# A change to a kernel

A Trainium2 kernel in Tile. Each change is traced through the code before it is run; then its result is given, and at the end why.

## The inputs

From the reference program:

~~~python
kernel_name = 'mk_adaln_d1_jaxref_r4_48d38d'
~~~

The reference program's inputs, by name, type and shape:

~~~text
L0_attn_x: float32 [4, 1024, 256]
L0_attn_w_qkv: float32 [768, 256]
L0_attn_b_qkv: float32 [768]
L0_attn_w_o: float32 [256, 256]
L0_attn_b_o: float32 [256]
L0_ffn_gate_weight: float32 [32, 256]
L0_ffn_e_score_correction_bias: float32 [32]
L0_ffn_experts_gate_up: float32 [32, 256, 256]
L0_ffn_experts_down: float32 [32, 256, 128]
L0_ffn_shared_gate_w: float32 [256, 256]
L0_ffn_shared_up_w: float32 [256, 256]
L0_ffn_shared_down_w: float32 [256, 256]
L0_c: float32 [4, 256]
L0_wmod: float32 [256, 1536]
~~~

## The kernel

This version passes the check below. Parts that the changes do not touch are left out, as marked.

~~~python
from contextlib import ExitStack
import concourse.bass as bass
import concourse.tile as tile
from concourse import mybir
from concourse.masks import make_identity
from concourse._compat import with_exitstack
F32 = mybir.dt.float32
I32 = mybir.dt.int32
AF = mybir.ActivationFunctionType
ALU = mybir.AluOpType
AX = mybir.AxisListType
P = 128
B, S, D = 4, 1024, 256
H, HD = 16, 16
NG = H // 4
VD = HD + 1
VW = H * VD + 15
VW += VW % 2
NT = B * S // P
TB = S // P
KK = D // P
E, I, TOP_K, N_GROUP, TOPK_GROUP = 32, 128, 6, 8, 4
GS = E // N_GROUP
GROUPS = ((0, 1, 2), (3,))
ROUTE_SCALE = 2.5
EPS = 1e-5
NBLK = [-(-(len(bs) * S * TOP_K + E * (P - 1)) // (4 * P)) * 4 for bs in GROUPS]
LOWEST = -3.0e38
TAKEN = 3.0e38
@with_exitstack
def kernel_body(
    ctx: ExitStack,
    tc: tile.TileContext,
    x: bass.AP,
    cT: bass.AP,
    wmod: bass.AP,
    wqT: bass.AP,
    wkT: bass.AP,
# ... lines 39 to 51 left out
):
    nc = tc.nc
    const = ctx.enter_context(tc.tile_pool(name="const", bufs=1))
    psum = ExitStack()
    ps1 = psum.enter_context(tc.tile_pool(name="ps1", bufs=7, space=bass.MemoryType.PSUM))
    ps2 = psum.enter_context(tc.tile_pool(name="ps2", bufs=1, space=bass.MemoryType.PSUM))
    def bank(name):
        return ps1.tile([P, 512], F32, tag="bank", name=name)
    x_sb = const.tile([P, NT, D], F32, name="x_sb")
# ... lines 61 to 63 left out
    ident = const.tile([P, P], F32, name="ident")
    make_identity(nc, ident)
    nhalf = const.tile([P, TB], F32, name="nhalf")
    nc.gpsimd.memset(nhalf, -0.5)
    sa = const.tile([P, KK, B], F32, name="sa")
    ca1 = const.tile([P, KK, B], F32, name="ca1")
    dram = ctx.enter_context(tc.tile_pool(name="dram", bufs=2, space=bass.MemoryType.DRAM))
    mod_rows = dram.tile([B, 4, D], F32, name="mod_rows", bufs=1)
    def run(*steps):
        steps = list(steps)
        while steps:
            for s in list(steps):
                if next(s, s) is s:
                    steps.remove(s)
    def chain(*parts):
        for p in parts:
            yield from p
    lnp = ctx.enter_context(tc.tile_pool(name="lnp", bufs=2))
    fr1 = ctx.enter_context(tc.tile_pool(name="fr1", bufs=1))
    fr2 = ctx.enter_context(tc.tile_pool(name="fr2", bufs=2))
    fr3 = ctx.enter_context(tc.tile_pool(name="fr3", bufs=3))
    fr4 = ctx.enter_context(tc.tile_pool(name="fr4", bufs=B))
    attn = ExitStack()
    wp = attn.enter_context(tc.tile_pool(name="wp", bufs=1))
    wq_sb = wp.tile([P, KK, D], F32, name="wq_sb")
    wk_sb = wp.tile([P, KK, D], F32, name="wk_sb")
    wv_sb = wp.tile([P, KK, VW], F32, name="wv_sb")
    wo_sb = wp.tile([P, KK, D], F32, name="wo_sb")
    bq_sb = wp.tile([P, KK], F32, name="bq_sb")
    bk_sb = wp.tile([P, KK], F32, name="bk_sb")
    bv_sb = wp.tile([P, VW], F32, name="bv_sb")
    bo_sb = wp.tile([P, D], F32, name="bo_sb")
    ga = wp.tile([P, B, D], F32, name="ga")
    with tc.tile_pool(name="setup", bufs=1) as sp:
        cT_sb = sp.tile([P, KK, B], F32, name="cT_sb")
        wmod_sb = sp.tile([P, KK, 6 * D], F32, name="wmod_sb")
        nc.scalar.dma_start(out=cT_sb, in_=cT)
        nc.scalar.dma_start(out=wmod_sb, in_=wmod)
        for dst, src in (
            (wq_sb, wqT), (wk_sb, wkT), (wv_sb, wvT), (bq_sb, bq), (bk_sb, bk),
            (bv_sb, bv.partition_broadcast(P)),
            (wo_sb, woT), (bo_sb, bo.partition_broadcast(P)),
        ):
# ... lines 107 to 111 left out
        sc = sp.tile([P, KK, B], F32, name="sc")
# ... lines 113 to 129 left out
        rows = sp.tile([B, 4, D], F32, name="rows")
# ... lines 131 to 142 left out
        for part in (0, 3):
            row = rows[:, part, :]
            sgn = sp.tile([B, D], F32, name=f"sgn_{part}", tag="sgn")
            nc.vector.tensor_scalar(sgn, row, 0.0, 2.0, ALU.is_ge, ALU.mult)
            neg = sp.tile([B, D], F32, name=f"neg_{part}", tag="neg")
            nc.vector.tensor_scalar(neg, row, -1.0, 0.25, ALU.mult, ALU.max)
            nc.vector.tensor_max(row, row, neg)
            nc.vector.scalar_tensor_tensor(row, sgn, -1.0, row, ALU.add, ALU.mult)
        nc.sync.dma_start(out=mod_rows[:, :, :], in_=rows)
        nc.sync.dma_start(out=ga, in_=mod_rows[:, 0, :].partition_broadcast(P))
    def statistics_steps(b, name, res):
        st = lnp.tile([P, TB, 6], F32, name=f"st_{name}_{b}", tag="st")
        mv = lnp.tile([P, TB, 2], F32, name=f"mv_{name}_{b}", tag="mv")
        for t in range(TB):
            nc.vector.bn_stats(st[:, t, :], x_sb[:, b * TB + t, :])
            nc.vector.bn_aggr(mv[:, t, :], st[:, t, :])
            if t % 2:
                yield
        ve = lnp.tile([P, TB], F32, name=f"ve_{name}_{b}", tag="ve")
        rstd = lnp.tile([P, TB], F32, name=f"rstd_{name}_{b}", tag="rstd")
        nc.vector.tensor_scalar(ve, mv[:, :, 1], EPS, None, ALU.add)
        nc.gpsimd.tensor_tensor(rstd, ve, nhalf, ALU.pow)
        res.extend((mv, rstd))
    def layernorm_T(b, scale1, shift, dst):
        res = []
        yield from statistics_steps(b, "a", res)
        mv, rstd = res
        yield
        for half in range(2):
            xn = fr2.tile([P, 4, D], F32, name=f"xn_{b}_{half}", tag="turn")
            for i in range(4):
                t = half * 4 + i
                nc.vector.tensor_scalar(
                    xn[:, i, :], x_sb[:, b * TB + t, :],
                    mv[:, t, 0:1], rstd[:, t : t + 1], ALU.subtract, ALU.mult,
                )
                if i % 2:
                    yield
            for kk in range(KK):
                pt = bank(f"pt_{b}_{half}_{kk}")
                for i in range(4):
                    nc.tensor.transpose(
                        pt[:, i * P : (i + 1) * P], xn[:, i, kk * P : (kk + 1) * P], ident
                    )
                nc.vector.tensor_scalar(
                    dst[:, kk, half * 512 : (half + 1) * 512], pt,
                    scale1[:, kk, b : b + 1], shift[:, kk, b : b + 1], ALU.mult, ALU.add,
                )
                yield
    gate_sb = fr1.tile([P, KK, E], F32, name="gate_sb")
    eb_sb = fr1.tile([P, E], F32, name="eb_sb")
    nc.scalar.dma_start(out=gate_sb, in_=gateT)
    nc.scalar.dma_start(out=eb_sb, in_=ebias.partition_broadcast(P))
    ones = fr1.tile([P, P], F32, name="ones")
    nc.gpsimd.memset(ones, 1.0)
    before = fr1.tile([P, P], F32, name="before")
    nc.gpsimd.affine_select(
        before, ones, pattern=[[1, P]], compare_op=ALU.is_gt, fill=0.0, base=0,
        channel_multiplier=-1,
    )
    upto = fr1.tile([P, P], F32, name="upto")
    nc.gpsimd.affine_select(
        upto, ones, pattern=[[1, P]], compare_op=ALU.is_ge, fill=0.0, base=0,
        channel_multiplier=-1,
    )
    going = fr1.tile([P, E * TB], F32, name="going")
    nc.gpsimd.memset(going, 1.0)
    nc.gpsimd.memset(going.rearrange("p (e t) -> p e t", t=TB)[:, :, 0:1], 0.0)
    thresholds = fr1.tile([E, NT], F32, name="thresholds")
    blocks = fr1.tile([E, max(NBLK)], F32, name="blocks")
    nc.gpsimd.iota(
        thresholds, pattern=[[P, NT]], base=0, channel_multiplier=0,
        allow_small_or_imprecise_dtypes=True,
    )
    nc.gpsimd.iota(
        blocks, pattern=[[1, max(NBLK)]], base=0, channel_multiplier=0,
        allow_small_or_imprecise_dtypes=True,
    )
    zero = fr1.tile([P, D], F32, name="zero")
    nc.gpsimd.memset(zero, 0.0)
    xds = [
        dram.tile([n * P, D], F32, name=f"xd_{i}", bufs=1) for i, n in enumerate(NBLK)
    ]
    def clear_steps():
        for xd, n in zip(xds, NBLK):
            rows = xd.rearrange("(n p r) d -> n p r d", p=P, r=8)
            for i in range(n // 8):
                nc.sync.dma_start(out=rows[i], in_=zero.unsqueeze(1).to_broadcast([P, 8, D]))
                yield
    h2s, h2ds, chosens, combs, ranks, carries, counts = ({} for _ in range(7))
    places, weights, numbers, scatters = ({} for _ in range(4))
    def temp(b, slot, a, c):
        t = fr1.tile([P, TB * (E + 8)], F32, name=f"temp_{b}_{slot}", tag=f"temp{slot}")
        return t[:, : a * c].rearrange("p (a c) -> p a c", c=c)
    def small(name, *shape, dtype=F32):
        return fr1.tile(list(shape), dtype, name=name, tag=name.rsplit("_", 1)[0])
    def front_steps(b):
        mods = small(f"mods_{b}", P, 2, D)
        nc.sync.dma_start(out=mods, in_=mod_rows[b, 1:3, :].partition_broadcast(P))
        res = []
        yield from statistics_steps(b, "f", res)
        mv, rstd = res
        yield
        h2 = h2s[b] = fr2.tile([P, TB, D], F32, name=f"h2_{b}", tag="h2")
        for t in range(TB):
            h = h2[:, t, :]
            nc.vector.tensor_scalar(
                h, x_sb[:, b * TB + t, :], mv[:, t, 0:1], rstd[:, t : t + 1],
                ALU.subtract, ALU.mult,
            )
            nc.gpsimd.tensor_mul(h, h, mods[:, 1, :])
            nc.gpsimd.tensor_add(h, h, mods[:, 0, :])
            yield
        for _ in range(3):
            yield
        h2d = h2ds[b] = dram.tile([S, D], F32, name=f"h2d_{b}", bufs=1)
        nc.sync.dma_start(out=h2d.rearrange("(t p) d -> p t d", p=P), in_=h2)
        logits = temp(b, 0, TB, E)
        for half in range(2):
            h2T = fr2.tile([P, KK, 512], F32, name=f"h2T_{b}_{half}", tag="turn")
# ... lines 263 to 330 left out
        chosen = chosens[b] = fr3.tile([P, E, TB], F32, name=f"chosen_{b}", tag="chosen")
        chosen_t = chosen.rearrange("p e t -> p t e")
        nc.vector.tensor_scalar(chosen_t, mrep[:, :, :E], TAKEN, None, ALU.is_ge)
        comb = combs[b] = fr3.tile([P, TB, E], F32, name=f"comb_{b}", tag="comb")
# ... lines 335 to 349 left out
        earlier = temp(b, 2, 1, E * TB)[:, 0, :]
# ... lines 351 to 355 left out
        first = b == GROUPS[0][0] or b == GROUPS[1][0]
        rank = ranks[b] = fr3.tile([P, E, TB], F32, name=f"rank_{b}", tag="rank")
# ... lines 358 to 370 left out
        carry = carries[b] = fr3.tile([P, E], F32, name=f"carry_{b}", tag="carry")
        count = counts[b] = fr3.tile([E, 1], F32, name=f"count_{b}", tag="count")
        if first:
            nc.vector.tensor_copy(carry, pc[:, :E])
            nc.vector.tensor_copy(count, pc[:E, E : E + 1])
        else:
            nc.vector.tensor_add(carry, carries[b - 1], pc[:, :E])
            nc.vector.tensor_add(count, counts[b - 1], pc[:E, E : E + 1])
        yield
    def place_steps(gi):
        bs, nblk = GROUPS[gi], NBLK[gi]
        nt = len(bs) * TB
        above = small(f"above_{gi}", E, NT)[:, :nt]
        nc.vector.tensor_scalar(above, thresholds[:, :nt], counts[bs[-1]], None, ALU.is_lt)
        need = small(f"need_{gi}", E, P)
        nc.vector.tensor_reduce(need[:, 0:1], above, AX.X, ALU.add)
        nc.vector.tensor_scalar(need, ones[:E, :], need[:, 0:1], None, ALU.mult)
        yield
        pb = bank(f"pb_{gi}")
        nc.tensor.matmul(pb[:, :E], need, before[:E, :E], start=True, stop=True)
        nc.tensor.matmul(pb[:E, E : E + 1], upto[:E, :E], need[:, 0:1], start=True, stop=True)
        base = small(f"base_{gi}", P, E)
        nc.vector.tensor_scalar(base, pb[:, :E], float(P), 1.0, ALU.mult, ALU.add)
        end = small(f"end_{gi}", E, 1)
        nc.vector.tensor_copy(end, pb[:E, E : E + 1])
        past = small(f"past_{gi}", E, max(NBLK))[:, :nblk]
        nc.vector.tensor_scalar(past, blocks[:, :nblk], end, None, ALU.is_ge)
        yield
        pe = bank(f"pe_{gi}")
        nc.tensor.matmul(pe[0:1, :nblk], ones[:E, 0:1], past, start=True, stop=True)
        number = numbers[gi] = fr1.tile([1, nblk], I32, name=f"number_{gi}")
        nc.vector.tensor_scalar(
            number, pe[0:1, :nblk], float(E - 1), float(2 * I), ALU.min, ALU.mult
        )
        yield
        for b in bs[::-1]:
            place = temp(b, 1, E, TB)
            nc.vector.tensor_add(
                place, ranks[b], base.unsqueeze(2).to_broadcast([P, E, TB])
            )
            nc.vector.tensor_mul(place, place, chosens[b])
            p8 = small(f"p8_{b}", P, TB, 8)
            yield
            for t in range(TB):
                nc.vector.max(p8[:, t, :], place[:, :, t])
                if t % 4 == 3:
                    yield
            pi = places[b] = fr4.tile([P, TB, 8], I32, name=f"pi_{b}", tag="pi")
            nc.vector.tensor_scalar(pi, p8, -1.0, 0.0, ALU.add, ALU.max)
            wk = weights[b] = fr4.tile([P, TB, 8], F32, name=f"wk_{b}", tag="wk")
            for k in range(TOP_K):
                is_k = temp(b, 2, TB, E)
                nc.vector.tensor_tensor(
                    is_k, place.rearrange("p e t -> p t e"),
                    p8[:, :, k : k + 1].to_broadcast([P, TB, E]), ALU.is_equal,
                )
                nc.vector.tensor_mul(is_k, is_k, combs[b])
                nc.vector.tensor_reduce(wk[:, :, k], is_k, AX.X, ALU.add)
                yield
    def scatter_steps(gi):
        scatters[gi] = []
        bs = GROUPS[gi][1:] + GROUPS[gi][:1]
        for n, b in enumerate(bs):
            for t in range(TB):
                if t == 1 and n == 1:
                    c = bs[n + 1]
                    h2s[c] = fr2.tile([P, TB, D], F32, name=f"h2_again_{c}", tag="h2")
                    nc.sync.dma_start(
                        out=h2s[c], in_=h2ds[c].rearrange("(t p) d -> p t d", p=P)
                    )
                for k in range(TOP_K):
                    i = nc.gpsimd.indirect_dma_start(
                        out=xds[gi][:, :],
                        out_offset=bass.IndirectOffsetOnAxis(
                            ap=places[b][:, t, k : k + 1], axis=0
                        ),
                        in_=h2s[b][:, t, :], in_offset=None,
                    )
                    scatters[gi].append(i.ins)
                    tc.declare_no_dep(i.ins, group=f"scatter_{gi}", reason="rows of their own")
                    tc.add_to_no_dep_group(f"scatter_{gi}", i.ins)
                    if k % 2:
                        yield
    ap1 = attn.enter_context(tc.tile_pool(name="ap1", bufs=1))
    ap2 = attn.enter_context(tc.tile_pool(name="ap2", bufs=2))
    ap3 = attn.enter_context(tc.tile_pool(name="ap3", bufs=3))
    qTs, kTs, mxs = [], [], []
    for i in range(3):
        qTs.append(wp.tile([P, S], F32, name=f"qT_{i}"))
        kTs.append(wp.tile([P, S], F32, name=f"kT_{i}"))
        nc.gpsimd.memset(kTs[i], 1.0)
    for i in range(2):
        mxs.append(wp.tile([P, TB, P], F32, name=f"mx_{i}"))
        nc.gpsimd.memset(mxs[i], 0.0)
    NU = B * NG
    NQ = 4 * TB
    hT, v_sb, qcs, kcs, parts, pTs, pos, ovs, ocs, rds = ({} for _ in range(10))
    def hT_steps(b):
        hT[b] = ap1.tile([P, KK, S], F32, name=f"hT_{b}", tag="hT")
        yield from layernorm_T(b, ca1, sa, hT[b])
    def v_step(b, i):
        t, cols = i // 2, slice(i % 2 * VW // 2, (i % 2 + 1) * VW // 2)
        if i == 0:
            v_sb[b] = ap2.tile([P, TB, VW], F32, name=f"v_{b}", tag="v")
        pv = bank(f"pv_{b}_{i}")
        for kk in range(KK):
            nc.tensor.matmul(
                pv[:, : VW // 2], hT[b][:, kk, t * P : (t + 1) * P], wv_sb[:, kk, cols],
                start=(kk == 0), stop=(kk == KK - 1),
            )
        nc.vector.tensor_add(v_sb[b][:, t, cols], pv[:, : VW // 2], bv_sb[:, cols])
    def project(n, i):
        b, hg = divmod(n, NG)
        ch = hg // 2
        if i == 0:
            qcs[n] = ap1.tile([P, S], F32, name=f"qc_{n}", tag="qc")
            kcs[n] = ap1.tile([P, S], F32, name=f"kc_{n}", tag="kc")
        w, cols = (wq_sb, wk_sb)[i // 4], slice(i % 4 * 256, (i % 4 + 1) * 256)
        pq = bank(f"pq_{n}_{i}")
        for kk in range(KK):
            nc.tensor.matmul(
                pq[:, :256], w[:, kk, ch * P : (ch + 1) * P], hT[b][:, kk, cols],
                start=(kk == 0), stop=(kk == KK - 1),
            )
        if w is wq_sb:
            q_v = qcs[n].rearrange("p (j c a) -> p j c a", j=4, c=4)
            nc.scalar.activation(
                q_v[:, :, :, i % 4 * 16 : (i % 4 + 1) * 16],
                pq[:, :256].rearrange("p (a c j) -> p j c a", c=4, j=4),
                AF.Identity, bias=bq_sb[:, ch : ch + 1],
            )
        else:
            nc.scalar.activation(
                kcs[n][:, cols], pq[:, :256], AF.Identity, bias=bk_sb[:, ch : ch + 1]
            )
    def spread(n):
        nc.gpsimd.memset(qTs[n % 3], 0.0)
        for src, dst in ((qcs[n - n % 2], qTs[n % 3]), (kcs[n - n % 2], kTs[n % 3])):
            for g in range(4):
                r0 = (n % 2 * 4 + g) * HD
                nc.sync.dma_start(out=dst[32 * g : 32 * g + HD, :], in_=src[r0 : r0 + HD, :])
    def maxima(n, m):
        if m == 0:
            parts[n] = ap2.tile([P, 2, TB, 4], F32, name=f"part_{n}", tag="part")
# ... lines 515 to 524 left out
    def take_off_maxima(n, half):
        mx, part, qT = mxs[n % 2], parts[n], qTs[n % 3]
        tiles = slice(4 * half, 4 * half + 4)
        nc.vector.tensor_max(
            mx[:, tiles, :].rearrange("p i (g r) -> p i g r", r=32)[:, :, :, HD],
            part[:, 0, tiles, :], part[:, 1, tiles, :],
        )
        pmx = bank(f"pmx_{n}_{half}")
        for i in range(4):
            nc.tensor.transpose(pmx[:, i * P : (i + 1) * P], mx[:, half * 4 + i, :], ident)
        cols = slice(half * 512, (half + 1) * 512)
        nc.vector.tensor_sub(qT[:, cols], qT[:, cols], pmx)
    def exponentials(n, m):
        half, kc, pr = m // 16, m // 2 % TB, 1 - m % 2
        if m % 2 == 0:
            pTs[n, half, kc] = ap3.tile([P, 4, 512], F32, name=f"pT_{n}_{half}_{kc}", tag="pT")
# ... lines 541 to 549 left out
    def values(n, half, kc):
        b, hg = divmod(n, NG)
        if kc == 0:
            pos[n, half] = ps2.tile([P, 512], F32, name=f"po_{n}_{half}", tag="po")
        for g in range(4):
            v0 = (hg * 4 + g) * VD
            nc.tensor.matmul(
                pos[n, half][32 * g : 32 * g + 32, :],
                v_sb[b][:, kc, v0 : v0 + 32], pTs[n, half, kc][:, g, :],
                start=(kc == 0), stop=(kc == TB - 1),
            )
    def take_values(n, half):
        if half == 0:
            ovs[n] = ap2.tile([P, 2, 512], F32, name=f"ov_{n}", tag="ov")
        nc.vector.tensor_copy(ovs[n][:, half, :], pos[n, half])
    def gather(n):
        sums = ap2.tile([64, 64], F32, name=f"sums_{n}", tag="sums")
        sums_v = sums.rearrange("(r g) a -> g r a", g=4)
        for g in range(4):
            nc.sync.dma_start(
                out=sums_v[g],
                in_=ovs[n][32 * g + HD : 32 * g + VD, :, :].rearrange(
                    "o i (r a) -> o (i r) a", a=64
                ),
            )
        od = dram.tile([2, 8, HD, 4, 64], F32, name=f"od_{n}", tag="od")
        for g in range(4):
            nc.sync.dma_start(
                out=od[:, :, :, g, :].rearrange("k r d a -> d (k r) a"),
                in_=ovs[n][32 * g : 32 * g + HD, :, :].rearrange("d i (r a) -> d (i r) a", a=64),
            )
        ocs[n] = ap2.tile([P, 2, 4, 64], F32, name=f"oc_{n}", tag="oc")
        nc.sync.dma_start(
            out=ocs[n].rearrange("p k g a -> p k (g a)"),
            in_=od.rearrange("k r d g a -> (r d) k (g a)"),
        )
        nc.vector.reciprocal(sums, sums)
        inv = dram.tile([2, 8, 4, 64], F32, name=f"inv_{n}", tag="inv")
        nc.sync.dma_start(out=inv.rearrange("k r g a -> (k r g) a"), in_=sums)
        rds[n] = ap1.tile([P, 2, 4, 64], F32, name=f"rd_{n}", tag="rd")
        for r in range(8):
            nc.sync.dma_start(
                out=rds[n][r * HD : (r + 1) * HD, :, :, :].rearrange("d k g a -> d k (g a)"),
                in_=inv[:, r, :, :].rearrange("k g a -> k (g a)").partition_broadcast(HD),
            )
    def beside(n):
        return nc.gpsimd if n < NU - 4 else nc.vector
    def normalize(n):
        beside(n).tensor_mul(
            ocs[n].rearrange("p k g a -> p (k g a)"), ocs[n].rearrange("p k g a -> p (k g a)"),
            rds[n].rearrange("p k g a -> p (k g a)"),
        )
    def project_out(n, i):
        b, hg = divmod(n, NG)
        pp = bank(f"pp_{n}_{i}")
        for k in range(2):
            nc.tensor.matmul(
                pp[:, :D],
                ocs[n][:, k, 2 * i : 2 * i + 2, :].rearrange("p g a -> p (g a)"),
                wo_sb[:, k, :],
                start=(k == 0), stop=(k == 1),
            )
        tmp = ap2.tile([P, D], F32, name=f"tmp_{n}_{i}", tag="tmp")
        nc.vector.tensor_add(tmp, pp[:, :D], bo_sb)
        xs = x_sb[:, b * TB + 2 * hg + i, :]
        beside(n).tensor_mul(tmp, tmp, ga[:, b, :])
        beside(n).tensor_add(xs, xs, tmp)
    jobs = {}
    def at(quad, fn, *args):
        jobs.setdefault(quad, []).append(lambda: fn(*args))
    for b in range(B):
        q = NQ * NG * b
        if b > 0:
            steps = hT_steps(b)
# ... lines 624 to 638 left out
    for n in range(NU):
# ... lines 640 to 643 left out
        last = q + 2 * NQ
        at(last, take_values, n, 1)
        at(last, gather, n)
        at(last + 9, normalize, n)
        for i in range(2):
            at(last + 21 + 2 * i, project_out, n, i)
    clear = clear_steps()
    for k in range(sum(NBLK) // 8):
        at(10 + 7 * k, lambda: next(clear, None))
    fronts = {b: front_steps(b) for b in range(B)}
    last = chain(fronts[2], place_steps(0), scatter_steps(0))
    for b in range(2):
        for k in range(4 * NQ):
            at(NQ * (NG * b + 5) + 25 + k, lambda s=fronts[b]: next(s, None))
    for k in range(NQ * (NU + 1) - NQ * (NG * 2 + 5) - 25):
        for _ in range(2):
            at(NQ * (NG * 2 + 5) + 25 + k, lambda: next(last, None))
    run(hT_steps(0))
    for i in range(8):
        project(0, i)
    spread(0)
    for quad in range(max(jobs) + 1):
        n, m = divmod(quad, NQ)
        if n < NU:
            maxima(n, m)
        n, m = divmod(quad - NQ, NQ)
        if 0 <= n < NU:
            exponentials(n, m)
        n, m = divmod(quad - NQ - 2, NQ)
        if 0 <= n < NU and m % 2 == 0:
            values(n, m // 16, m // 2 % TB)
        for job in jobs.get(quad, ()):
            job()
    run(last)
    attn.close()
    psum.close()
    ps1 = ctx.enter_context(tc.tile_pool(name="ps1f", bufs=8, space=bass.MemoryType.PSUM))
    fp = ctx.enter_context(tc.tile_pool(name="fp", bufs=1))
    f2 = ctx.enter_context(tc.tile_pool(name="f2", bufs=2))
    f3 = ctx.enter_context(tc.tile_pool(name="f3", bufs=3))
    sw1 = fp.tile([P, 2, KK, 2 * I], F32, name="sw1")
    sw2 = fp.tile([P, 2, D], F32, name="sw2")
    nc.sync.dma_start(out=sw1, in_=sguT.rearrange("s p k i -> p s k i"))
    nc.sync.dma_start(out=sw2, in_=sdnT.rearrange("s p d -> p s d"))
    wgu = fp.tile([P, KK, E * 2 * I], F32, name="wgu")
    wdn = fp.tile([P, E * D], F32, name="wdn")
    assert D == 2 * I
    for q in range(4):
        w = slice(q * E * D // 4, (q + 1) * E * D // 4)
        for kk in range(KK):
            nc.sync.dma_start(out=wgu[:, kk, w], in_=guT[:, kk, w])
        nc.sync.dma_start(out=wdn[:, w], in_=dnT[:, w])
    regs = [nc.tensor.alloc_register(f"expert_{i}") for i in range(4)]
    gbs, yds = {}, {}
    def load_gb(b):
        if b not in gbs:
            gbs[b] = f2.tile([P, D], F32, name=f"gb_{b}", tag="gb")
            nc.sync.dma_start(out=gbs[b], in_=mod_rows[b, 3, :].partition_broadcast(P))
        return gbs[b]
    def four_tiles(name, src, queue):
        xg = fr2.tile([P, 4, D], F32, name=f"xg_{name}", tag="turn")
        return xg, queue.dma_start(out=xg, in_=src)
    def turned(name, xg):
        pt = bank(f"px_{name}").rearrange("p (k j r) -> p k j r", k=KK, j=2)
        for j in range(2):
            for kk in range(KK):
                nc.tensor.transpose(pt[:, kk, j, :], xg[:, j, kk * P : (kk + 1) * P], ident)
        xT = f3.tile([P, KK, 2, P], F32, name=f"xT_{name}", tag="xT")
        nc.scalar.copy(xT, pt)
        return xT
    def shared_steps(b):
        gb = load_gb(b)
        hv = h2ds[b].rearrange("(n j p) d -> n p j d", p=P, j=4)
        xg, xT = {}, {}
        def turn(n):
            if n % 2 == 0:
                xg[n // 2] = four_tiles(f"sh_{b}_{n}", hv[n // 2], nc.scalar)[0]
            xT[n] = turned(f"sh_{b}_{n}", xg[n // 2][:, n % 2 * 2 : n % 2 * 2 + 2, :])
        turn(0)
        for n in range(4):
            acts = []
            if n < 3:
                turn(n + 1)
            for s in range(2):
                gu = bank(f"gu_{b}_{n}_{s}").rearrange("p (j r) -> p j r", j=2)
                for j in range(2):
                    for kk in range(KK):
                        nc.tensor.matmul(
                            gu[:, j, :], sw1[:, s, kk, j * I : (j + 1) * I],
                            xT[n][:, kk, :, :].rearrange("p j r -> p (j r)"),
                            start=(kk == 0), stop=(kk == KK - 1),
                        )
                sg = f2.tile([P, 256], F32, name=f"ssg_{b}_{n}_{s}", tag="sg")
                nc.scalar.activation(sg, gu[:, 0, :], AF.Silu)
                a = f2.tile([P, 256], F32, name=f"sa_{b}_{n}_{s}", tag=("a", "aT")[s])
                nc.vector.tensor_mul(a, sg, gu[:, 1, :])
                acts.append(a)
                yield
            pn = bank(f"pn_{b}_{n}")
            for j in range(2):
                for s in range(2):
                    nc.tensor.matmul(
                        pn[:, j * D : (j + 1) * D], acts[s][:, j * P : (j + 1) * P],
                        sw2[:, s, :], start=(s == 0), stop=(s == 1),
                    )
            t = b * TB + n * 2
            so = f2.tile([P, 2, D], F32, name=f"so_{b}_{n}", tag="y")
            nc.vector.tensor_mul(
                so, pn.rearrange("p (j d) -> p j d", d=D),
                gb.unsqueeze(1).to_broadcast([P, 2, D]),
            )
            nc.vector.tensor_add(x_sb[:, t : t + 2, :], x_sb[:, t : t + 2, :], so)
            yield
    def expert_steps(gi):
        xv = xds[gi].rearrange("(n j p) d -> n p j d", p=P, j=4)
        yds[gi] = dram.tile([NBLK[gi] * P, D], F32, name=f"yd_{gi}", bufs=1)
        yv = yds[gi].rearrange("(n j p) d -> n p j d", p=P, j=2)
        n_pairs = NBLK[gi] // 2
        xg, xT, aT, ex = {}, {}, {}, {}
        def load(m):
            xg[m], ins = four_tiles(f"{gi}_{m}", xv[m], nc.sync)
            for i in scatters[gi]:
                tc.add_manual_dep(
                    ins.ins, i.name,
                    mybir.DependencyInfo(mybir.DependencyClass.Sync, mybir.DependencyReason.DATA),
                    reason="all rows of the block",
                )
        def turn(n):
            if n % 2 == 0:
                load(n // 2)
            xT[n] = turned(f"{gi}_{n}", xg[n // 2][:, n % 2 * 2 : n % 2 * 2 + 2, :])
        def up(n):
            ex[n] = []
            for j in range(2):
                reg = regs[2 * (n % 2) + j]
                nc.tensor.reg_load(reg, numbers[gi][0:1, 2 * n + j : 2 * n + j + 1])
                ex[n].append(nc.tensor.snap(reg, min_val=0, max_val=(E - 1) * 2 * I))
            pg = bank(f"pg_{gi}_{n}").rearrange("p (j i) -> p j i", j=2)
            for j in range(2):
                for kk in range(KK):
                    nc.tensor.matmul(
                        pg[:, j, :], xT[n][:, kk, j, :],
                        wgu[:, kk, bass.ds(ex[n][j], 2 * I)],
                        start=(kk == 0), stop=(kk == KK - 1),
                    )
            sg = f2.tile([P, 2, I], F32, name=f"sg_{gi}_{n}", tag="sg")
            nc.scalar.activation(sg, pg[:, :, :I], AF.Silu)
            a = f2.tile([P, 2, I], F32, name=f"a_{gi}_{n}", tag="a")
            nc.vector.tensor_mul(a, sg, pg[:, :, I:])
            return a
        def turn_back(n, a):
            pt = bank(f"pa_{gi}_{n}")
            for j in range(2):
                nc.tensor.transpose(pt[:, j * P : (j + 1) * P], a[:, j, :], ident)
            aT[n] = f2.tile([P, 2, P], F32, name=f"aT_{gi}_{n}", tag="aT")
            nc.vector.tensor_copy(aT[n], pt[:, : 2 * P].rearrange("p (j r) -> p j r", j=2))
        def down(n):
            py = bank(f"py_{gi}_{n}").rearrange("p (j d) -> p j d", j=2)
            for j in range(2):
                nc.tensor.matmul(
                    py[:, j, :], aT[n][:, j, :], wdn[:, bass.ds(ex[n][j], D)],
                    start=True, stop=True,
                )
            y = f2.tile([P, 2, D], F32, name=f"y_{gi}_{n}", tag="y")
            nc.scalar.copy(y, py)
            nc.sync.dma_start(out=yv[n], in_=y)
        turn(0)
        turn(1)
        for n in range(n_pairs + 1):
            a = up(n) if n < n_pairs else None
            if n + 2 < n_pairs:
                turn(n + 2)
            if n > 0:
                down(n - 1)
            if n < n_pairs:
                turn_back(n, a)
            yield
    n_rows = 0
    def combine_steps(gi):
        nonlocal n_rows
        for b in GROUPS[gi]:
            gbs.pop(b, None)
            gb = load_gb(b)
            for t in range(TB):
                acc = f2.tile([P, D], F32, name=f"acc_{b}_{t}", tag="acc")
                for k in range(TOP_K):
                    yk = rows[:, n_rows % TB, :]
                    n_rows += 1
                    nc.gpsimd.indirect_dma_start(
                        out=yk, out_offset=None, in_=yds[gi][:, :],
                        in_offset=bass.IndirectOffsetOnAxis(
                            ap=places[b][:, t, k : k + 1], axis=0
                        ),
                    )
                    w = weights[b][:, t, k : k + 1]
                    if k == 0:
                        nc.vector.tensor_scalar(acc, yk, w, None, ALU.mult)
                    else:
                        nc.vector.scalar_tensor_tensor(acc, yk, w, acc, ALU.mult, ALU.add)
                nc.vector.tensor_mul(acc, acc, gb)
                xs = x_sb[:, b * TB + t, :]
                nc.vector.tensor_add(xs, xs, acc)
                nc.sync.dma_start(out=out_v[:, b * TB + t, :], in_=xs)
                yield
    run(
        chain(*(shared_steps(b) for b in GROUPS[0]), expert_steps(0)),
        chain(fronts[3], place_steps(1), scatter_steps(1)),
    )
    rows = fr2.tile([P, TB, D], F32, name="y_rows", tag="h2")
    combining = combine_steps(0)
    for n, _ in enumerate(chain(shared_steps(3), expert_steps(1))):
        if n % 2:
            next(combining, None)
    run(chain(combining, combine_steps(1)))
def _layout(i):
    import numpy as np
    f = {k: np.asarray(v) for k, v in i.items()}
    def chunks(a):
        return a.reshape(KK, P, -1).transpose(1, 0, 2)
# ... lines 863 to 892 left out
def kernel(**inputs):
# ... lines 894 to 898 left out
    for name, a in _layout(inputs).items():
        a = np.ascontiguousarray(a)
        arrays[f"in_{name}_dram"] = a
        args.append(
            nc.dram_tensor(
# ... lines 904 to 906 left out
    args.append(nc.dram_tensor("out_dram", (NT * P, D), F32, kind="ExternalOutput").ap())
# ... lines 908 to 912 left out
~~~

## The check

Each version is built for the chip and then run in the instruction-level simulator with its race detector on. The run must end, and the outputs must be finite and agree with the reference within bounds. A version can fail by a data race, a semaphore race, a deadlock, NaN or inf, wrong values, a read of memory that it has not written, or a refusal by the build. The simulator fills memory that was never written with NaN and refuses most reads of bytes that still belong to an earlier tile. Tile gives a tile its slot at its first write; tiles of one tag take their slots in the order in which the code first writes them, while other ready work may be reordered; a deadlock over slots is found when the kernel is built. The race detector takes semaphore waits and drains, with what follows from them, as order. Queue order serves between TensorE's matmuls and transposes, except in the row-tile case below; on another engine it does not order a compute instruction's write after an earlier compute instruction's read, whatever the distance. It also counts as data races, when nothing orders them, two engines on one PSUM bank and 32-partition quadrant, reads included; two matmuls from different row tiles of one tiling mode into one bank and quadrant; and two Pool instructions in which different Q7 cores both read or both write the same 16 partitions, the cores being counted from each operand's start partition. A wait on an engine's compute instruction covers its earlier compute instructions. Most reads of SBUF or PSUM bytes last written under another tensor's name are refused, padding included.

## Change 1, to the kernel above

~~~diff
--- before.py
+++ after.py
@@ -25,6 +25,7 @@
 ROUTE_SCALE = 2.5
 EPS = 1e-5
 NBLK = [-(-(len(bs) * S * TOP_K + E * (P - 1)) // (4 * P)) * 4 for bs in GROUPS]
+XW = D + 16
 LOWEST = -3.0e38
 TAKEN = 3.0e38
 @with_exitstack
@@ -93,7 +94,6 @@
     bk_sb = wp.tile([P, KK], F32, name="bk_sb")
     bv_sb = wp.tile([P, VW], F32, name="bv_sb")
     bo_sb = wp.tile([P, D], F32, name="bo_sb")
-    ga = wp.tile([P, B, D], F32, name="ga")
     with tc.tile_pool(name="setup", bufs=1) as sp:
         cT_sb = sp.tile([P, KK, B], F32, name="cT_sb")
         wmod_sb = sp.tile([P, KK, 6 * D], F32, name="wmod_sb")
@@ -149,7 +149,6 @@
             nc.vector.tensor_max(row, row, neg)
             nc.vector.scalar_tensor_tensor(row, sgn, -1.0, row, ALU.add, ALU.mult)
         nc.sync.dma_start(out=mod_rows[:, :, :], in_=rows)
-        nc.sync.dma_start(out=ga, in_=mod_rows[:, 0, :].partition_broadcast(P))
     def statistics_steps(b, name, res):
         st = lnp.tile([P, TB, 6], F32, name=f"st_{name}_{b}", tag="st")
         mv = lnp.tile([P, TB, 2], F32, name=f"mv_{name}_{b}", tag="mv")
@@ -209,28 +208,42 @@
     nc.gpsimd.memset(going, 1.0)
     nc.gpsimd.memset(going.rearrange("p (e t) -> p e t", t=TB)[:, :, 0:1], 0.0)
     thresholds = fr1.tile([E, NT], F32, name="thresholds")
-    blocks = fr1.tile([E, max(NBLK)], F32, name="blocks")
+    own = fr1.tile([P, max(NBLK)], F32, name="own")
+    slots = fr1.tile([P, TOP_K], F32, name="slots")
+    sources = fr1.tile([P, NT], F32, name="sources")
     nc.gpsimd.iota(
         thresholds, pattern=[[P, NT]], base=0, channel_multiplier=0,
         allow_small_or_imprecise_dtypes=True,
     )
-    nc.gpsimd.iota(
-        blocks, pattern=[[1, max(NBLK)]], base=0, channel_multiplier=0,
-        allow_small_or_imprecise_dtypes=True,
-    )
-    zero = fr1.tile([P, D], F32, name="zero")
-    nc.gpsimd.memset(zero, 0.0)
+    for t, pattern, first, mult in (
+        (own, [[P, max(NBLK)]], 1, 1), (slots, [[1, TOP_K]], 0, 0),
+        (sources, [[P * TOP_K, NT]], P, TOP_K),
+    ):
+        nc.gpsimd.iota(
+            t, pattern=pattern, base=first, channel_multiplier=mult,
+            allow_small_or_imprecise_dtypes=True,
+        )
     xds = [
-        dram.tile([n * P, D], F32, name=f"xd_{i}", bufs=1) for i, n in enumerate(NBLK)
+        dram.tile([n * P, XW], F32, name=f"xd_{i}", bufs=1) for i, n in enumerate(NBLK)
+    ]
+    yds = [
+        dram.tile([P + len(bs) * S * TOP_K, D], F32, name=f"yd_{i}", bufs=1)
+        for i, bs in enumerate(GROUPS)
     ]
     def clear_steps():
+        zero = ap1.tile([P, XW], F32, name="zero")
+        nc.gpsimd.memset(zero, 0.0)
+        nc.gpsimd.iota(
+            zero[:, D + 8 : D + 9], pattern=[[1, 1]], base=0, channel_multiplier=1,
+            allow_small_or_imprecise_dtypes=True,
+        )
         for xd, n in zip(xds, NBLK):
-            rows = xd.rearrange("(n p r) d -> n p r d", p=P, r=8)
+            rows = xd.rearrange("(n r p) d -> n p r d", p=P, r=8)
             for i in range(n // 8):
-                nc.sync.dma_start(out=rows[i], in_=zero.unsqueeze(1).to_broadcast([P, 8, D]))
-                yield
-    h2s, h2ds, chosens, combs, ranks, carries, counts = ({} for _ in range(7))
-    places, weights, numbers, scatters = ({} for _ in range(4))
+                nc.sync.dma_start(out=rows[i], in_=zero.unsqueeze(1).to_broadcast([P, 8, XW]))
+                yield
+    h2s, h2ds, chosens, combs, ranks, carries, counts, bases, placed = ({} for _ in range(9))
+    places, weights, numbers, scatters, backs = ({} for _ in range(5))
     def temp(b, slot, a, c):
         t = fr1.tile([P, TB * (E + 8)], F32, name=f"temp_{b}_{slot}", tag=f"temp{slot}")
         return t[:, : a * c].rearrange("p (a c) -> p a c", c=c)
@@ -243,20 +256,21 @@
         yield from statistics_steps(b, "f", res)
         mv, rstd = res
         yield
-        h2 = h2s[b] = fr2.tile([P, TB, D], F32, name=f"h2_{b}", tag="h2")
+        h2 = h2s[b] = fr2.tile([P, TB, XW], F32, name=f"h2_{b}", tag="h2")
+        eng = nc.gpsimd if b + 1 < B else nc.vector
         for t in range(TB):
-            h = h2[:, t, :]
+            h = h2[:, t, :D]
             nc.vector.tensor_scalar(
                 h, x_sb[:, b * TB + t, :], mv[:, t, 0:1], rstd[:, t : t + 1],
                 ALU.subtract, ALU.mult,
             )
-            nc.gpsimd.tensor_mul(h, h, mods[:, 1, :])
-            nc.gpsimd.tensor_add(h, h, mods[:, 0, :])
+            eng.tensor_mul(h, h, mods[:, 1, :])
+            eng.tensor_add(h, h, mods[:, 0, :])
             yield
         for _ in range(3):
             yield
         h2d = h2ds[b] = dram.tile([S, D], F32, name=f"h2d_{b}", bufs=1)
-        nc.sync.dma_start(out=h2d.rearrange("(t p) d -> p t d", p=P), in_=h2)
+        nc.sync.dma_start(out=h2d.rearrange("(t p) d -> p t d", p=P), in_=h2[:, :, :D])
         logits = temp(b, 0, TB, E)
         for half in range(2):
             h2T = fr2.tile([P, KK, 512], F32, name=f"h2T_{b}_{half}", tag="turn")
@@ -377,7 +391,7 @@
             nc.vector.tensor_add(carry, carries[b - 1], pc[:, :E])
             nc.vector.tensor_add(count, counts[b - 1], pc[:E, E : E + 1])
         yield
-    def place_steps(gi):
+    def base_steps(gi):
         bs, nblk = GROUPS[gi], NBLK[gi]
         nt = len(bs) * TB
         above = small(f"above_{gi}", E, NT)[:, :nt]
@@ -389,12 +403,12 @@
         pb = bank(f"pb_{gi}")
         nc.tensor.matmul(pb[:, :E], need, before[:E, :E], start=True, stop=True)
         nc.tensor.matmul(pb[:E, E : E + 1], upto[:E, :E], need[:, 0:1], start=True, stop=True)
-        base = small(f"base_{gi}", P, E)
+        base = bases[gi] = small(f"base_{gi}", P, E)
         nc.vector.tensor_scalar(base, pb[:, :E], float(P), 1.0, ALU.mult, ALU.add)
         end = small(f"end_{gi}", E, 1)
-        nc.vector.tensor_copy(end, pb[:E, E : E + 1])
+        nc.vector.tensor_scalar(end, pb[:E, E : E + 1], float(P), None, ALU.mult)
         past = small(f"past_{gi}", E, max(NBLK))[:, :nblk]
-        nc.vector.tensor_scalar(past, blocks[:, :nblk], end, None, ALU.is_ge)
+        nc.vector.tensor_scalar(past, own[:E, :nblk], end, None, ALU.is_ge)
         yield
         pe = bank(f"pe_{gi}")
         nc.tensor.matmul(pe[0:1, :nblk], ones[:E, 0:1], past, start=True, stop=True)
@@ -403,13 +417,14 @@
             number, pe[0:1, :nblk], float(E - 1), float(2 * I), ALU.min, ALU.mult
         )
         yield
-        for b in bs[::-1]:
+    def place_steps(gi, bs):
+        for b in bs:
             place = temp(b, 1, E, TB)
             nc.vector.tensor_add(
-                place, ranks[b], base.unsqueeze(2).to_broadcast([P, E, TB])
+                place, ranks[b], bases[gi].unsqueeze(2).to_broadcast([P, E, TB])
             )
             nc.vector.tensor_mul(place, place, chosens[b])
-            p8 = small(f"p8_{b}", P, TB, 8)
+            p8 = placed[b] = fr4.tile([P, TB, 8], F32, name=f"p8_{b}", tag="p8")
             yield
             for t in range(TB):
                 nc.vector.max(p8[:, t, :], place[:, :, t])
@@ -429,14 +444,20 @@
                 yield
     def scatter_steps(gi):
         scatters[gi] = []
-        bs = GROUPS[gi][1:] + GROUPS[gi][:1]
-        for n, b in enumerate(bs):
+        first = GROUPS[gi][0]
+        order = GROUPS[gi][1:] + GROUPS[gi][:1]
+        for n, b in enumerate(order):
+            h2 = h2s[b]
+            nc.gpsimd.memset(h2[:, :, D + 8 :], 0.0)
+            nc.gpsimd.tensor_copy(h2[:, :, D : D + 8], placed[b])
+            t0 = (b - first) * TB
+            nc.gpsimd.tensor_copy(h2[:, :, D + 8], sources[:, t0 : t0 + TB])
             for t in range(TB):
-                if t == 1 and n == 1:
-                    c = bs[n + 1]
-                    h2s[c] = fr2.tile([P, TB, D], F32, name=f"h2_again_{c}", tag="h2")
-                    nc.sync.dma_start(
-                        out=h2s[c], in_=h2ds[c].rearrange("(t p) d -> p t d", p=P)
+                if t == 4 and n == 1:
+                    c = order[2]
+                    h2s[c] = fr2.tile([P, TB, XW], F32, name=f"h2_again_{c}", tag="h2")
+                    nc.gpsimd.dma_start(
+                        out=h2s[c][:, :, :D], in_=h2ds[c].rearrange("(t p) d -> p t d", p=P)
                     )
                 for k in range(TOP_K):
                     i = nc.gpsimd.indirect_dma_start(
@@ -451,6 +472,13 @@
                     tc.add_to_no_dep_group(f"scatter_{gi}", i.ins)
                     if k % 2:
                         yield
+    def after_all(load, earlier):
+        for i in earlier:
+            tc.add_manual_dep(
+                load.ins, i.name,
+                mybir.DependencyInfo(mybir.DependencyClass.Sync, mybir.DependencyReason.DATA),
+                reason="rows of any of them",
+            )
     ap1 = attn.enter_context(tc.tile_pool(name="ap1", bufs=1))
     ap2 = attn.enter_context(tc.tile_pool(name="ap2", bufs=2))
     ap3 = attn.enter_context(tc.tile_pool(name="ap3", bufs=3))
@@ -464,7 +492,7 @@
         nc.gpsimd.memset(mxs[i], 0.0)
     NU = B * NG
     NQ = 4 * TB
-    hT, v_sb, qcs, kcs, parts, pTs, pos, ovs, ocs, rds = ({} for _ in range(10))
+    hT, v_sb, qcs, kcs, parts, pTs, pos, ovs, ocs, rds, gas = ({} for _ in range(11))
     def hT_steps(b):
         hT[b] = ap1.tile([P, KK, S], F32, name=f"hT_{b}", tag="hT")
         yield from layernorm_T(b, ca1, sa, hT[b])
@@ -563,6 +591,10 @@
             ovs[n] = ap2.tile([P, 2, 512], F32, name=f"ov_{n}", tag="ov")
         nc.vector.tensor_copy(ovs[n][:, half, :], pos[n, half])
     def gather(n):
+        b = n // NG
+        if n % NG == 0:
+            gas[b] = ap2.tile([P, D], F32, name=f"ga_{b}", tag="ga")
+            nc.sync.dma_start(out=gas[b], in_=mod_rows[b, 0, :].partition_broadcast(P))
         sums = ap2.tile([64, 64], F32, name=f"sums_{n}", tag="sums")
         sums_v = sums.rearrange("(r g) a -> g r a", g=4)
         for g in range(4):
@@ -612,7 +644,7 @@
         tmp = ap2.tile([P, D], F32, name=f"tmp_{n}_{i}", tag="tmp")
         nc.vector.tensor_add(tmp, pp[:, :D], bo_sb)
         xs = x_sb[:, b * TB + 2 * hg + i, :]
-        beside(n).tensor_mul(tmp, tmp, ga[:, b, :])
+        beside(n).tensor_mul(tmp, tmp, gas[b])
         beside(n).tensor_add(xs, xs, tmp)
     jobs = {}
     def at(quad, fn, *args):
@@ -651,13 +683,25 @@
     for k in range(sum(NBLK) // 8):
         at(10 + 7 * k, lambda: next(clear, None))
     fronts = {b: front_steps(b) for b in range(B)}
-    last = chain(fronts[2], place_steps(0), scatter_steps(0))
+    def both(*steps):
+        steps = list(steps)
+        while steps:
+            for s in list(steps):
+                if next(s, s) is s:
+                    steps.remove(s)
+            yield
+    routing = chain(fronts[2], base_steps(0), place_steps(0, (1,)))
+    placing = both(place_steps(0, (2, 0)), scatter_steps(0))
     for b in range(2):
         for k in range(4 * NQ):
             at(NQ * (NG * b + 5) + 25 + k, lambda s=fronts[b]: next(s, None))
+    def third():
+        if next(routing, routing) is routing:
+            next(placing, None)
+        else:
+            next(routing, None)
     for k in range(NQ * (NU + 1) - NQ * (NG * 2 + 5) - 25):
-        for _ in range(2):
-            at(NQ * (NG * 2 + 5) + 25 + k, lambda: next(last, None))
+        at(NQ * (NG * 2 + 5) + 25 + k, third)
     run(hT_steps(0))
     for i in range(8):
         project(0, i)
@@ -674,7 +718,7 @@
             values(n, m // 16, m // 2 % TB)
         for job in jobs.get(quad, ()):
             job()
-    run(last)
+    run(placing)
     attn.close()
     psum.close()
     ps1 = ctx.enter_context(tc.tile_pool(name="ps1f", bufs=8, space=bass.MemoryType.PSUM))
@@ -694,21 +738,21 @@
             nc.sync.dma_start(out=wgu[:, kk, w], in_=guT[:, kk, w])
         nc.sync.dma_start(out=wdn[:, w], in_=dnT[:, w])
     regs = [nc.tensor.alloc_register(f"expert_{i}") for i in range(4)]
-    gbs, yds = {}, {}
+    gbs = {}
     def load_gb(b):
         if b not in gbs:
             gbs[b] = f2.tile([P, D], F32, name=f"gb_{b}", tag="gb")
             nc.sync.dma_start(out=gbs[b], in_=mod_rows[b, 3, :].partition_broadcast(P))
         return gbs[b]
     def four_tiles(name, src, queue):
-        xg = fr2.tile([P, 4, D], F32, name=f"xg_{name}", tag="turn")
-        return xg, queue.dma_start(out=xg, in_=src)
+        xg = fr2.tile([P, 4, XW], F32, name=f"xg_{name}", tag="turn")
+        return xg, queue.dma_start(out=xg[:, :, : src.shape[2]], in_=src)
     def turned(name, xg):
         pt = bank(f"px_{name}").rearrange("p (k j r) -> p k j r", k=KK, j=2)
         for j in range(2):
             for kk in range(KK):
                 nc.tensor.transpose(pt[:, kk, j, :], xg[:, j, kk * P : (kk + 1) * P], ident)
-        xT = f3.tile([P, KK, 2, P], F32, name=f"xT_{name}", tag="xT")
+        xT = f2.tile([P, KK, 2, P], F32, name=f"xT_{name}", tag="xT")
         nc.scalar.copy(xT, pt)
         return xT
     def shared_steps(b):
@@ -718,7 +762,7 @@
         def turn(n):
             if n % 2 == 0:
                 xg[n // 2] = four_tiles(f"sh_{b}_{n}", hv[n // 2], nc.scalar)[0]
-            xT[n] = turned(f"sh_{b}_{n}", xg[n // 2][:, n % 2 * 2 : n % 2 * 2 + 2, :])
+            xT[n] = turned(f"sh_{b}_{n}", xg[n // 2][:, n % 2 * 2 : n % 2 * 2 + 2, :D])
         turn(0)
         for n in range(4):
             acts = []
@@ -747,7 +791,7 @@
                         sw2[:, s, :], start=(s == 0), stop=(s == 1),
                     )
             t = b * TB + n * 2
-            so = f2.tile([P, 2, D], F32, name=f"so_{b}_{n}", tag="y")
+            so = f3.tile([P, 2, D], F32, name=f"so_{b}_{n}", tag="y")
             nc.vector.tensor_mul(
                 so, pn.rearrange("p (j d) -> p j d", d=D),
                 gb.unsqueeze(1).to_broadcast([P, 2, D]),
@@ -756,22 +800,27 @@
             yield
     def expert_steps(gi):
         xv = xds[gi].rearrange("(n j p) d -> n p j d", p=P, j=4)
-        yds[gi] = dram.tile([NBLK[gi] * P, D], F32, name=f"yd_{gi}", bufs=1)
-        yv = yds[gi].rearrange("(n j p) d -> n p j d", p=P, j=2)
+        backs[gi] = []
         n_pairs = NBLK[gi] // 2
-        xg, xT, aT, ex = {}, {}, {}, {}
+        xg, xT, aT, ex, to = {}, {}, {}, {}, {}
         def load(m):
             xg[m], ins = four_tiles(f"{gi}_{m}", xv[m], nc.sync)
-            for i in scatters[gi]:
-                tc.add_manual_dep(
-                    ins.ins, i.name,
-                    mybir.DependencyInfo(mybir.DependencyClass.Sync, mybir.DependencyReason.DATA),
-                    reason="all rows of the block",
-                )
+            after_all(ins, scatters[gi])
+            slot = f2.tile([P, 4, TOP_K], F32, name=f"slot_{gi}_{m}", tag="slot")
+            nc.vector.tensor_tensor(
+                slot, xg[m][:, :, D : D + TOP_K],
+                own[:, 4 * m : 4 * m + 4].unsqueeze(2).to_broadcast([P, 4, TOP_K]),
+                ALU.is_equal,
+            )
+            nc.vector.tensor_mul(slot, slot, slots.unsqueeze(1).to_broadcast([P, 4, TOP_K]))
+            number = f2.tile([P, 4], F32, name=f"slotn_{gi}_{m}", tag="slotn")
+            nc.vector.tensor_reduce(number, slot, AX.X, ALU.add)
+            to[m] = f3.tile([P, 4], I32, name=f"to_{gi}_{m}", tag="to")
+            nc.vector.tensor_add(to[m], number, xg[m][:, :, D + 8])
         def turn(n):
             if n % 2 == 0:
                 load(n // 2)
-            xT[n] = turned(f"{gi}_{n}", xg[n // 2][:, n % 2 * 2 : n % 2 * 2 + 2, :])
+            xT[n] = turned(f"{gi}_{n}", xg[n // 2][:, n % 2 * 2 : n % 2 * 2 + 2, :D])
         def up(n):
             ex[n] = []
             for j in range(2):
@@ -804,9 +853,19 @@
                     py[:, j, :], aT[n][:, j, :], wdn[:, bass.ds(ex[n][j], D)],
                     start=True, stop=True,
                 )
-            y = f2.tile([P, 2, D], F32, name=f"y_{gi}_{n}", tag="y")
+            y = f3.tile([P, 2, D], F32, name=f"y_{gi}_{n}", tag="y")
             nc.scalar.copy(y, py)
-            nc.sync.dma_start(out=yv[n], in_=y)
+            for j in range(2):
+                i = nc.gpsimd.indirect_dma_start(
+                    out=yds[gi][:, :],
+                    out_offset=bass.IndirectOffsetOnAxis(
+                        ap=to[n // 2][:, n % 2 * 2 + j : n % 2 * 2 + j + 1], axis=0
+                    ),
+                    in_=y[:, j, :], in_offset=None,
+                )
+                backs[gi].append(i.ins)
+                tc.declare_no_dep(i.ins, group=f"back_{gi}", reason="rows of their own")
+                tc.add_to_no_dep_group(f"back_{gi}", i.ins)
         turn(0)
         turn(1)
         for n in range(n_pairs + 1):
@@ -818,38 +877,46 @@
             if n < n_pairs:
                 turn_back(n, a)
             yield
-    n_rows = 0
+    ring = []
+    n_ring = 0
     def combine_steps(gi):
-        nonlocal n_rows
-        for b in GROUPS[gi]:
+        nonlocal n_ring
+        yv = yds[gi][P:, :].rearrange("(t p k) d -> t p k d", p=P, k=TOP_K)
+        for n, b in enumerate(GROUPS[gi]):
             gbs.pop(b, None)
             gb = load_gb(b)
             for t in range(TB):
-                acc = f2.tile([P, D], F32, name=f"acc_{b}_{t}", tag="acc")
-                for k in range(TOP_K):
-                    yk = rows[:, n_rows % TB, :]
-                    n_rows += 1
-                    nc.gpsimd.indirect_dma_start(
-                        out=yk, out_offset=None, in_=yds[gi][:, :],
-                        in_offset=bass.IndirectOffsetOnAxis(
-                            ap=places[b][:, t, k : k + 1], axis=0
-                        ),
-                    )
-                    w = weights[b][:, t, k : k + 1]
-                    if k == 0:
-                        nc.vector.tensor_scalar(acc, yk, w, None, ALU.mult)
-                    else:
-                        nc.vector.scalar_tensor_tensor(acc, yk, w, acc, ALU.mult, ALU.add)
+                for i in range(0, TOP_K, 2):
+                    yk = ring[n_ring % len(ring)]
+                    n_ring += 1
+                    load = nc.sync.dma_start(out=yk, in_=yv[n * TB + t, :, i : i + 2, :])
+                    after_all(load, backs[gi])
+                    if i == 0:
+                        acc = yk[:, 0, :]
+                    for k in range(2):
+                        w = weights[b][:, t, i + k : i + k + 1]
+                        if i + k == 0:
+                            nc.vector.tensor_scalar(acc, acc, w, None, ALU.mult)
+                        else:
+                            nc.vector.scalar_tensor_tensor(
+                                acc, yk[:, k, :], w, acc, ALU.mult, ALU.add
+                            )
                 nc.vector.tensor_mul(acc, acc, gb)
                 xs = x_sb[:, b * TB + t, :]
                 nc.vector.tensor_add(xs, xs, acc)
                 nc.sync.dma_start(out=out_v[:, b * TB + t, :], in_=xs)
                 yield
-    run(
-        chain(*(shared_steps(b) for b in GROUPS[0]), expert_steps(0)),
-        chain(fronts[3], place_steps(1), scatter_steps(1)),
-    )
-    rows = fr2.tile([P, TB, D], F32, name="y_rows", tag="h2")
+    routing = chain(fronts[3], base_steps(1), place_steps(1, (3,)))
+    scattering = scatter_steps(1)
+    for n, _ in enumerate(chain(*(shared_steps(b) for b in GROUPS[0]), expert_steps(0))):
+        if next(routing, routing) is not routing:
+            next(routing, None)
+        elif n % 2:
+            next(scattering, None)
+    run(scattering)
+    for i in range(2):
+        rows = fr2.tile([P, TB, XW], F32, name=f"y_rows_{i}", tag="h2")
+        ring.extend(rows[:, j : j + 2, :D] for j in range(0, TB, 2))
     combining = combine_steps(0)
     for n, _ in enumerate(chain(shared_steps(3), expert_steps(1))):
         if n % 2:
~~~

### Trace

1. Hunks in order.
- `XW = D + 16` = 272.
- `ga` leaves `wp`.
- `blocks` and the `fr1` tile `zero` go. `own`, `slots` and `sources` come. `xds` rows become 272 wide. `yds` moves up, with P + 6·S·len(bs) rows.
- `clear_steps` owns an `ap1` tile `zero` and uses the row order `(n r p)`.
- `h2` becomes 272 wide, and batch 3 scales on Vector.
- `place_steps` is split, and `p8` goes to `fr4`.
- `scatter_steps` writes columns 256 and up. `h2_again` loads on the Pool queue at t == 4.
- `gas` is in `ap2`. `routing`/`placing` drive the jobs.
- `xg` is wider, `xT` goes to f2, and `y`/`so` go to f3.
- The experts scatter `y` into `yds`, and the combine loads plain rows through `ring`.

2. Clear counts. Group 0: 18432 + 4064 = 22496, over 512 rounds up to 44, so NBLK = 176. Group 1: 10208 gives 80. Clears are 22 + 10 = 32, matching `sum(NBLK) // 8` = 32 jobs, the last at quad 10 + 217 = 227. Row 1024n + 128r + p is filled from partition p, so column 264 holds row mod 128 = p. `ap1` exists before the first `next(clear)`. `zero` is fully memset before the iota rewrites one column. Closed.

3. Does `past` still mean the same? `own[e, k]` = 1 + e + 128k and `end` = 128·c. With e ≤ 31, k = c−1 gives at most 128c − 96, below `end`; k = c gives at least 128c + 1. So the result equals k ≥ c. Closed.

4. Is every address of the return path right? A place is row + 1. `load(m)` takes row 512m + 128j + p, and `own[:, 4m + j]` is that row + 1. m = 0, j = 0, p = 0 gives 1; the last, m = 43, j = 3, p = 127, gives 22528. Column 256 + k holds place k, so exactly one k matches and the reduction yields k. `sources` is 128 + 768t' + 6p, with t' = 8(b − first) + t. The combine views `yds[gi][P:, :]` as `(t p k)` and reads tile `n * TB + t`, the same row. The maximum for group 0 is 128 + 768·23 + 762 + 5 = 18559, the last of 18560 rows. fp32 is exact here, and the output to I32 is a Vector write to SBUF. Closed.

5. Who writes the new columns? `memset(h2[:, :, D + 8 :])`, the copy of `placed[b]` to 256..263, then `sources` to 264. All three start at partition 0, so each Q7 core keeps its own partitions. `nc.vector.max` writes all eight entries of `p8` for every t. The scatter then reads 272 written columns. For `h2_again` the DMA fills :D, and the three Pool writes follow when n = 2 begins. Shared loads fill only 256 columns of `xg`, and `turned` is given `:D`. Closed.

6. Order of generators. `third` runs for 544 − 416 − 25 = 103 quads, up to two routing steps each. The yields in front_steps are partly left out. `placing` starts only after `routing` is spent, so `placed[1]` exists. Batch 1 takes 24 scatter steps, while placing batches 2 and 0 takes about nine steps each, so `placed[2]` and `placed[0]` are ready. Group 1 scatters after its own routing, and `run(scattering)` precedes `expert_steps(1)`.

7. Slots.
- h2: `h2_2` takes `h2_0`'s slot. `h2_again_0` is written after all of batch 1's scatters were coded, so it gets `h2_1`'s slot. `h2_3` can follow batch 2, and both `y_rows` come after `run(scattering)`.
- xT, two slots: `up(n)` precedes `turn(n+2)`, so only n+1 and n+2 stay live.
- to, three slots: at n = 2, `load(2)` makes three live; at n = 4, `load(3)` follows `down(1)`, the last use of `to[0]`.
- p8: four tiles, four slots. `base_0` is last read before `base_1`. ga has two slots for consecutive batches.
- turn: xg and h2T streams each keep one tile at a time in the printed lines. No cycle is found.

8. Space, in bytes per partition.
- Common: +512 turn, +1024 h2, +160 slots and sources, −1024 zero, +768 p8 = +1440.
- Attention adds −4096 ga, +1088 zero, +2048 gas = −960.
- The visible attention total is const 33376, lnp 640, fr1 12352, fr2 26112, fr3 9696, fr4 3072, wp 43456, ap1 19520, ap2 35840, ap3 24576 = 208640.
- The visible final phase is the common 85248 plus fp 104448, f2 12544 and f3 6240 = 208480.
- The old final phase was 83808 + 104448 + 14336 + 6144 = 208736. Both new peaks lie below it, and unseen tiles common to both versions do not alter that. Closed.

9. Do combine loads see finished rows? `backs[gi]` holds all of its group's writes before the first `after_all(load, backs[gi])`. Each token and k owns one row, so every row past 128 is written. The ring has 8 views. A tile uses 3 and accumulates in the first, whose reuse is eight loads later under Tile's tracking. Closed.

10. Padding rows. They carry place columns 0, so `slot` is 0 and `to` = p, in rows 0..127. Within one DMA the indices are unique: p against rows ≥ 128. The Trainium skill's duplicate rule for indirect scatter is met.

11. Across DMAs, do two writes meet? About 16 trailing blocks of group 0 are all padding, so j = 0 and j = 1 both write rows 0..127. `declare_no_dep` with group `back_{gi}` removes their order, and the three `y` slots order only pairs three apart. The skill says DMAs through one engine are not ordered. The reason "rows of their own" is thus untrue for these rows. The values are all 0 (zero rows through Silu and product), and rows below P are never read, so the result cannot change. Whether the detector compares run-time indirect rows or honours the declared group is not settled by the printed lines. This remains the open risk.

12. Remaining places. Batch 3's scaling on Vector has legal SBUF operands. `gather` loads `gas[b]` at n = 4b, before `project_out`. `h2[:, :, :D]` to `h2d` has matching shapes.

13. Weighing. Addresses, slots, space and the written state close. The riskiest access is the shared padding rows of `yds`, harmless in value through `yds[gi][P:, :]` but unordered. The forecast is a pass, with a data race on those rows as the main alternative.

Verdict before the run: it passes the check (chance of passing: 66 in 100).

### Result

The version failed with a data race.

~~~text
RaceCondition: Single-core race (core 0)
WRITE(yd_0_183) without proper synchronization with prior op WRITE(yd_0_183) that updates DMASW2_49 to 480, but this WRITE only waited on DMASW2_49 >= 464. Both are SDMA packets (numbered per (queue, engine) ring, over the whole run, in the order their producers registered them): prior is packet #234 on SWDGE queue 0 (qPoolDynamic) engine 11; current is packet #237 on SWDGE queue 0 (qPoolDynamic) engine 11: same ring (engine 11), but no packet from #234 up to (not including) #237 carries DMB or WB, and a bit on the later packet itself orders nothing before it. Remedy: DMB or WB on the earlier  [cut]
Prior Instruction I-12361 :  PL DMACopy wait:S[DMASW2_49]>=464 out=[dt.float32@yd_0_183_set:[[256, 18560], [1, 256]]] in=[dt.float32@y_0_20_12354_set+256:[[512, 128], [1, 256]], dt.int32@to_0_10_12213_set+1:[[4, 128], [1, 1]], R[Pool_last_index_12359]] queue=qPoolDynamic mode=Copy oob_is_err=True cce_op=AluOpType.bypass single_packet=False ant_dge_precooked=False  update:S[DMASW2_49]+=16
Current Instruction I-12449 :  PL DMACopy wait:S[Activation_49]>=1218 out=[dt.float32@yd_0_183_set:[[256, 18560], [1, 256]]] in=[dt.float32@y_0_22_12445_set:[[512, 128], [1, 256]], dt.int32@to_0_11_12304_set:[[4, 128], [1, 1]], R[Pool_last_index_12447]] queue=qPoolDynamic mode=Copy oob_is_err=True cce_op=AluOpType.bypass single_packet=False ant_dge_precooked=False  update:S[DMASW5_49]+=16
Current Instruction T
~~~

## Trying a fix

Step 11 found this fault, though not only trailing blocks bring it. `y_0_20` (j=1, block 41) and `y_0_22` (j=0, block 44) must both hold padding, whose targets are rows 0..127: WAW on ring 11, 480 against 464; the message is cut. Each block needs its own dump rows.

~~~diff
--- before.py
+++ after.py
@@ -27,4 +27,5 @@
 NBLK = [-(-(len(bs) * S * TOP_K + E * (P - 1)) // (4 * P)) * 4 for bs in GROUPS]
 XW = D + 16
+PAD = (max(NBLK) + 1) * P
 LOWEST = -3.0e38
 TAKEN = 3.0e38
@@ -218,5 +219,5 @@
     for t, pattern, first, mult in (
         (own, [[P, max(NBLK)]], 1, 1), (slots, [[1, TOP_K]], 0, 0),
-        (sources, [[P * TOP_K, NT]], P, TOP_K),
+        (sources, [[P * TOP_K, NT]], PAD, TOP_K),
     ):
         nc.gpsimd.iota(
@@ -228,5 +229,5 @@
     ]
     yds = [
-        dram.tile([P + len(bs) * S * TOP_K, D], F32, name=f"yd_{i}", bufs=1)
+        dram.tile([PAD + len(bs) * S * TOP_K, D], F32, name=f"yd_{i}", bufs=1)
         for i, bs in enumerate(GROUPS)
     ]
@@ -817,5 +818,6 @@
             nc.vector.tensor_reduce(number, slot, AX.X, ALU.add)
             to[m] = f3.tile([P, 4], I32, name=f"to_{gi}_{m}", tag="to")
-            nc.vector.tensor_add(to[m], number, xg[m][:, :, D + 8])
+            nc.vector.tensor_add(number, number, xg[m][:, :, D + 8])
+            nc.vector.tensor_max(to[m], number, own[:, 4 * m : 4 * m + 4])
         def turn(n):
             if n % 2 == 0:
@@ -882,5 +884,5 @@
     def combine_steps(gi):
         nonlocal n_ring
-        yv = yds[gi][P:, :].rearrange("(t p k) d -> t p k d", p=P, k=TOP_K)
+        yv = yds[gi][PAD:, :].rearrange("(t p k) d -> t p k d", p=P, k=TOP_K)
         for n, b in enumerate(GROUPS[gi]):
             gbs.pop(b, None)
~~~

A padding row's sum is p, below its `own`, so the maximum sends it to row + 1, at most 22528. Real targets start at PAD = 22656, so they keep their sum. All targets of a group then differ, and fp32 holds the largest, 41087, exactly. SBUF is unchanged; the two `yds` tiles grow to about 72 MB of DRAM. A later race in the combine, hidden so far, is the remaining risk; a pass is likely. Chance of passing: 83 in 100.

The patched version passed the check.

The pass confirms that no unordered pair of writes to the same rows is left in `yds` in this check; it is not a chip run. The patch cures the fault: "rows of their own" is now true, and the no-dependency group may stay. It gives up the compact dump area: 22656 rows stand ahead of each group's real rows instead of 128. The iota in `clear_steps` now does nothing useful, since `own` exceeds p, and could go.

## Why change 1 failed

The deciding rule is in the Trainium skill's DMA page: two DMAs through one engine and queue are not ordered, so a later write may land before an earlier one. What a kernel author has to order them is a wait on the first one's completion semaphore, and `declare_no_dep` had dropped that dependency. Before the change, plain stores to `yv[n]` gave every pair rows of its own, and padding shared none.

Only the checker objects: both writes carry zeros, and `yds[gi][P:, :]` never reads those rows.

The trace in hindsight. Step 11 found the collision but left it open: "Whether the detector compares run-time indirect rows or honours the declared group is not settled". The check takes semaphore waits and drains as order. A `declare_no_dep` supplies neither; it only removes a dependency. Harmless values are no exemption either, since the check lists a data race as a failure in itself. The step had already called "rows of their own" untrue, which should have decided the forecast.

The step was also too narrow: "About 16 trailing blocks of group 0 are all padding" is an estimate without a count behind it. The `E * (P - 1)` term in `NBLK` shows that every expert may leave a partial block, and the tails of two such blocks overlap at high p. Group 0 needs at least 18432 / 128 = 144 blocks for its real rows, so the reported blocks lie well before any trailing ones. The step's value argument holds, and so does its remark on the `y` slots, which order only pairs three or more apart; the reported pairs, 20 and 22, are two apart.

To carry over. When indirect DMA writes are put in a no-dependency group, check that every row, padding included, has a destination unique across all DMAs of the group, or that a wait orders the DMAs that share one. Equal values in rows never read do not excuse an overlap before this race detector.
